# A change to a kernel

A Trainium2 kernel in Tile for eight cores. Each change is traced through the code before it is run; then its result is given, and at the end why.

## The inputs

From the reference program:

~~~python
kernel_name = 'mk_flamingo_gated_d1_seqx_r4_378b94'
~~~

The reference program's inputs, by name, type and shape, before any split over the cores:

~~~text
x: bfloat16 [16, 256, 256]
ctx_1024: bfloat16 [16, 256, 256]
g_xattn: bfloat16 [1]
g_ffn: bfloat16 [1]
L0_xattn_gamma_media: bfloat16 [256]
L0_xattn_beta_media: bfloat16 [256]
L0_xattn_gamma_lat: bfloat16 [256]
L0_xattn_beta_lat: bfloat16 [256]
L0_xattn_Wq: bfloat16 [256, 1024]
L0_xattn_bq: bfloat16 [1024]
L0_xattn_Wkv: bfloat16 [256, 2048]
L0_xattn_bkv: bfloat16 [2048]
L0_xattn_Wo: bfloat16 [1024, 256]
L0_xattn_bo: bfloat16 [256]
L0_ffn_Wg: bfloat16 [256, 8]
L0_ffn_bg: bfloat16 [8]
L0_ffn_W1: bfloat16 [8, 256, 1024]
L0_ffn_b1: bfloat16 [8, 1024]
L0_ffn_W2: bfloat16 [8, 1024, 256]
L0_ffn_b2: bfloat16 [8, 256]
~~~

## The kernel

This version passes the check below.

~~~python
import numpy as np
from concourse import bass, mybir
from concourse.libnrt import PhysicalAddress, get_dma_mask_from_physical, logical_to_physical_core_id
AF = mybir.ActivationFunctionType
OP = mybir.AluOpType
AX = mybir.AxisListType
BF = mybir.dt.bfloat16
F32 = mybir.dt.float32
F16 = mybir.dt.float16
I32 = mybir.dt.int32
EN = mybir.EngineType
EPS = 1e-5
RMAX = 1e18
H, DH, D, INNER, E, F = 8, 128, 256, 1024, 8, 1024
def input_shard_spec():
    s = (("core_a", "core_b", "hbm"), None, None)
    return {"x": s, "ctx_1024": s}
def kernel(tc, ins, outs):
    nc = tc.nc
    ins = {k: v[(slice(None),) * len(v.shape)] for k, v in ins.items()}
    out = outs[0][:, :, :]
    consts_np = np.concatenate([np.eye(128), np.triu(np.ones((128, 128)), 1),
                                np.tile(np.arange(8), (128, 1))], axis=1).astype(np.float32)
    consts_d = nc.inline_tensor(consts_np, name="consts_c")
    iota1_d = nc.inline_tensor(np.tile(np.arange(1, 513, dtype=np.float16), (128, 1)), name="iota1_c")
    with (
        tc.sbuf_pool(name="const", bufs=1) as cp,
        tc.sbuf_pool(name="work", bufs=2) as wp,
        tc.psum_pool(name="ps", bufs=3) as ps,
        tc.manual_schedule(),
    ):
        Kern(tc, nc, ins, out, cp, wp, ps, consts_d, iota1_d).run()
class Kern:
    def __init__(self, tc, nc, ins, out, cp, wp, ps, consts_d, iota1_d):
        self.tc, self.nc, self.ins, self.out = tc, nc, ins, out
        self.cp, self.wp, self.ps = cp, wp, ps
        self.consts_d, self.iota1_d = consts_d, iota1_d
        self.only = None
        self.side = []
    def big(self):
        return self.ps.tile([128, 2, 256], F32, name="st", tag="st")
    def od(self):
        return self.ps.tile([128, 512], F32, name="od", tag="od", bufs=2)
    def mm(self, shape, dt=F32):
        if self.only is not None:
            v = self.only[:, 0:int(np.prod(shape[1:]))]
            return v.rearrange("p (a c) -> p a c", a=shape[1]) if len(shape) == 3 else v
        return self.ps.tile(shape, dt, name="mm", tag="mm")
    def load(self):
        nc, cp, ins = self.nc, self.cp, self.ins
        sp, act, pool = nc.sync, nc.scalar, nc.gpsimd
        self.xt = [cp.tile([128, 2, D], BF, name=f"xt{b}") for b in range(2)]
        self.ct = [cp.tile([128, 2, D], BF, name=f"ct{b}") for b in range(2)]
        xv = ins["x"].rearrange("b (n p) d -> b p n d", p=128)
        cv = ins["ctx_1024"].rearrange("b (n p) d -> b p n d", p=128)
        sp.dma_start(out=self.xt[0][:], in_=xv[0])
        act.dma_start(out=self.ct[0][:], in_=cv[0])
        consts = cp.tile([128, 264], F32, name="consts")
        sp.dma_start(out=consts[:], in_=self.consts_d[:])
        self.ident, self.tri, self.iota8 = consts[:, 0:128], consts[:, 128:256], consts[:, 256:264]
        rowsA = cp.tile([128, 128], BF, name="rowsA")
        rowsB = cp.tile([128, 128], BF, name="rowsB")
        nc.vector.memset(rowsA[:], 0.0)
        pool.memset(rowsB[:], 0.0)
        self.R = {}
        r0 = 0
        for nm, n, eng in (("L0_xattn_gamma_media", 2, act), ("L0_xattn_beta_media", 2, pool), ("L0_xattn_gamma_lat", 2, act),
                           ("L0_xattn_beta_lat", 2, pool), ("L0_xattn_bq", 8, act)):
            eng.dma_start(out=rowsA[r0:r0 + n, :], in_=ins[nm].rearrange("(n p) -> n p", p=128))
            self.R[nm] = (0, r0)
            r0 += n
        r0 = 0
        for nm, n in (("L0_ffn_b1", 64), ("L0_ffn_b2", 16), ("L0_xattn_bkv", 16)):
            src = ins[nm]
            src = src.flatten() if len(src.shape) > 1 else src
            pool.dma_start(out=rowsB[r0:r0 + n, :], in_=src.rearrange("(n p) -> n p", p=128))
            self.R[nm] = (1, r0)
            r0 += n
        self.rows = (rowsA, rowsB)
        self.wkv = cp.tile([128, 2, 2 * INNER], BF, name="wkv")
        wkv = ins["L0_xattn_Wkv"].rearrange("(k p) n -> p k n", p=128)
        self.wq = cp.tile([128, 2, INNER], BF, name="wq")
        wq = ins["L0_xattn_Wq"].rearrange("(k p) n -> p k n", p=128)
        sp.dma_start(out=self.wkv[:, :, 0:INNER], in_=wkv[:, :, 0:INNER])
        act.dma_start(out=self.wq[:], in_=wq)
        sp.dma_start(out=self.wkv[:, :, INNER:2 * INNER], in_=wkv[:, :, INNER:2 * INNER])
        sp.dma_start(out=self.xt[1][:], in_=xv[1])
        sp.dma_start(out=self.ct[1][:], in_=cv[1])
        self.wo = cp.tile([128, 8, D], BF, name="wo")
        sp.dma_start(out=self.wo[:], in_=ins["L0_xattn_Wo"].rearrange("(k p) n -> p k n", p=128))
        ga = cp.tile([128, 2], BF, name="ga")
        for i, nm in enumerate(("g_xattn", "g_ffn")):
            sp.dma_start(out=ga[:, i:i + 1], in_=ins[nm].rearrange("(o n) -> o n", o=1).broadcast_to([128, 1]))
        self.bob = cp.tile([128, D], BF, name="bob")
        sp.dma_start(out=self.bob[:], in_=ins["L0_xattn_bo"].rearrange("(o n) -> o n", o=1).broadcast_to([128, D]))
        bg = cp.tile([128, E], BF, name="bg")
        sp.dma_start(out=bg[:], in_=ins["L0_ffn_bg"].rearrange("(o n) -> o n", o=1).broadcast_to([128, E]))
        wg = cp.tile([128, 2, E], BF, name="wg")
        sp.dma_start(out=wg[:], in_=ins["L0_ffn_Wg"].rearrange("(k p) n -> p k n", p=128))
        self.iota1 = cp.tile([128, 512], F16, name="iota1")
        sp.dma_start(out=self.iota1[:], in_=self.iota1_d[:])
        self.w1 = [cp.tile([128, 2, F], BF, name=f"w1_{e}") for e in range(E)]
        self.w2 = [cp.tile([128, 8, D], BF, name=f"w2_{e}") for e in range(E)]
        self.identb = cp.tile([128, 128], BF, name="identb")
        pool.tensor_copy(self.identb[:], self.ident)
        self.trib = cp.tile([128, 128], BF, name="trib")
        pool.tensor_copy(self.trib[:], self.tri)
        self.onesb = cp.tile([128, 128], BF, name="onesb")
        pool.memset(self.onesb[:], 1.0)
        self.wgf = cp.tile([128, 2, E], F32, name="wgf")
        pool.tensor_scalar(self.wgf[:], wg[:], 1.0 / (1.0 + 1e-6), None, OP.mult)
        self.wg = wg
        self.mx = [cp.tile([128, 2, 8], F32, name=f"mx{b}") for b in range(2)]
        self.OH = [cp.tile([128, 2, 2, E], F32, name=f"OH{b}") for b in range(2)]
        self.base = [cp.tile([128, E], F32, name=f"base{b}") for b in range(2)]
        self.bgf = cp.tile([128, E], F32, name="bgf")
        pool.tensor_scalar(self.bgf[:], bg[:], 1.0 / (1.0 + 1e-6), None, OP.mult)
        nc.scalar.preload_act_table_set("natural_log_exp_and_others")
        self.ga = ga
        self.tg = cp.tile([128, 2], F32, name="tg")
        self.cols = [cp.tile([128, 128], F32, name=f"cols{t}") for t in range(2)]
        self.kvT = cp.tile([128, 2, 1024], BF, name="kvT")
        self.vv = cp.tile([128, 8, INNER], BF, name="vv", tag="share")
        self.oT = cp.tile([128, H, 512], BF, name="oT")
        self.xr = cp.tile([128, 4, D], F32, name="xr")
        self.x2 = cp.tile([128, 4, D], F32, name="x2")
        self.yT = [cp.tile([128, 2, 768], BF, name=f"yT{b}") for b in range(2)]
        self.ye = [cp.tile([128, 2, 256], BF, name=f"ye{b}") for b in range(2)]
        self.xnb = [cp.tile([128, 2, D], BF, name=f"xnb{b}") for b in range(2)]
        self.pos1 = [cp.tile([128, 2, E], F32, name=f"pos1_{b}") for b in range(2)]
        self.ci = [cp.tile([128, 16], I32, name=f"ci{b}") for b in range(2)]
        self.bad = [cp.tile([128, 1], I32, name=f"bad{b}") for b in range(2)]
        self.rc = [cp.tile([128, 16], F32, name=f"rc{b}") for b in range(2)]
        self.pw = [[cp.tile([128, 2, 2], F32, name=f"{nm}{b}") for nm in ("w12", "s12")] for b in range(2)]
        self.passes = [(b, e) for b in range(2) for e in range(E)]
        self.regs, self.sr, self.P_, self.xs, self.hT = {}, {}, {}, {}, {}
        self.q, self.k, self.S_, self.PT_, self.O_, self.T_ = {}, {}, {}, {}, {}, {}
    def load_expert(self, i):
        e = i // 2
        w, src = (self.w2[e], "L0_ffn_W2") if i % 2 else (self.w1[e], "L0_ffn_W1")
        self.nc.sync.dma_start(out=w[:], in_=self.ins[src][e].rearrange("(k p) n -> p k n", p=128))
    def col(self, nm, i, n=1):
        t, r0 = self.R[nm]
        return self.cols[t][:, r0 + i:r0 + i + n]
    def front_rest(self):
        yield from self.ln_steps(1)
        yield from self.bo_fold()
        yield from self.center_gate()
    def gap(self, n):
        for _ in range(n):
            yield
    def spawn(self, g):
        if self.only is None:
            self.side.append(g)
        else:
            for _ in g:
                pass
    def tick(self, n=1):
        for _ in range(n):
            while self.side:
                g = self.side.pop(0)
                try:
                    next(g)
                    self.side.append(g)
                    break
                except StopIteration:
                    pass
    def drain(self):
        while self.side:
            self.tick()
    def make_cols(self, t):
        nc = self.nc
        pc = self.mm([128, 128], BF)
        nc.tensor.transpose(pc[:], self.rows[t][:], self.identb[:])
        nc.vector.tensor_copy(self.cols[t][:], pc[:])
    def make_tg(self):
        nc, tg = self.nc, self.tg
        nc.scalar.activation(tg[:], self.ga[:], AF.Exp, scale=2.0)
        nc.vector.tensor_scalar(tg[:], tg[:], 1.0, None, OP.add)
        nc.vector.reciprocal(tg[:], tg[:])
        nc.vector.tensor_scalar(tg[:], tg[:], -2.0, 1.0, OP.mult, OP.add)
    def bo_fold(self):
        nc = self.nc
        bvb = self.wp.tile([128, 8, 128], BF, name="bvb", tag="ys")
        nc.gpsimd.tensor_copy(bvb[:], self.col("L0_xattn_bkv", 8, 8)[:, :, None].broadcast_to([128, 8, 128]))
        yield
        p = self.mm([128, D])
        for h in range(H):
            nc.tensor.matmul(p[:], bvb[:, h, :], self.wo[:, h, :], start=h == 0, stop=h == 7)
        t = self.wp.tile([128, D], F32, name="tbo", tag="r", bufs=6)
        nc.vector.tensor_tensor(t[:], p[:], self.bob[:], OP.add)
        yield
        for n in range(4):
            nc.vector.scalar_tensor_tensor(self.xr[:, n, :], t[:], self.tg[:, 0:1], self.xt[n // 2][:, n % 2, :], OP.mult, OP.add)
            if n % 2:
                yield
    def center_gate(self):
        nc = self.nc
        p = self.mm([128, E])
        for k in range(2):
            nc.tensor.matmul(p[:], self.onesb[:], self.wg[:, k, :], start=k == 0, stop=k == 1)
        nc.vector.scalar_tensor_tensor(self.wgf[:], p[:, None, :].broadcast_to([128, 2, E]), -1.0 / D / (1.0 + 1e-6), self.wgf[:],
                                       OP.mult, OP.add)
        yield
    def ln_steps(self, b):
        nc, wp = self.nc, self.wp
        srcs = [(self.xt[b], 0), (self.xt[b], 1), (self.ct[b], 0), (self.ct[b], 1)]
        mv = wp.tile([128, 4, 2], F32, name="mv4")
        for i, (t, n) in enumerate(srcs):
            st = wp.tile([128, 6], F32, name="st6", bufs=4)
            nc.vector.bn_stats(st[:], t[:, n, :])
            yield
            nc.vector.bn_aggr(mv[:, i, :], st[:])
            yield
        rs = wp.tile([128, 4], F32, name="rs4")
        nc.vector.tensor_scalar(rs[:, 0:2], mv[:, 0:2, 1], 1.0 + EPS, EPS * EPS, OP.mult, OP.add)
        yield
        nc.vector.tensor_scalar(rs[:, 2:4], mv[:, 2:4, 1], EPS, None, OP.add)
        yield
        nc.scalar.activation(rs[:], rs[:], AF.Ln)
        nc.scalar.activation(rs[:], rs[:], AF.Exp, scale=-0.5)
        yield
        xh = wp.tile([128, 4, D], BF, name="xh", tag="xn", bufs=1)
        for i, (t, n) in enumerate(srcs):
            nc.vector.tensor_scalar(xh[:, i, :], t[:, n, :], mv[:, i, 0:1], rs[:, i:i + 1], OP.subtract, OP.mult)
            yield
        pt = self.mm([128, 2, 2, 256], BF)
        for w, nm in enumerate(("lat", "media")):
            for k in range(2):
                for i in range(2):
                    nc.tensor.transpose(pt[:, w, k, i * 128:(i + 1) * 128], xh[:, 2 * w + i, k * 128:(k + 1) * 128], self.identb[:])
        for w, nm in enumerate(("lat", "media")):
            for k in range(2):
                o = b * 512 + (256 if nm == "lat" else 0)
                nc.vector.tensor_scalar(self.kvT[:, k, o:o + 256], pt[:, w, k, :], self.col(f"L0_xattn_gamma_{nm}", k),
                                        self.col(f"L0_xattn_beta_{nm}", k), OP.mult, OP.add)
                yield
    def proj_v(self, b, jt, c):
        nc = self.nc
        p = self.mm([128, 512])
        o = b * 512 + jt * 128
        for k in range(2):
            nc.tensor.matmul(p[:], self.kvT[:, k, o:o + 128], self.wkv[:, k, INNER + c * 512:INNER + (c + 1) * 512],
                             start=k == 0, stop=k == 1)
        dst = self.vv[:, 4 * b + jt, c * 512:(c + 1) * 512]
        if jt % 2 == 0 or (b and c):
            nc.scalar.copy(dst, p[:])
        else:
            nc.vector.tensor_copy(dst, p[:])
        self.tick()
    def kproj(self, u):
        nc = self.nc
        b, h = divmod(u, 8)
        k_ = self.wp.tile([128, 512], BF, name="k", bufs=4)
        p = self.mm([128, 512])
        for k in range(2):
            nc.tensor.matmul(p[:], self.wkv[:, k, h * 128:(h + 1) * 128], self.kvT[:, k, b * 512:(b + 1) * 512],
                             start=k == 0, stop=k == 1)
        nc.vector.tensor_copy(k_[:], p[:])
        self.k[u] = k_
        self.tick(3)
    def qproj(self, u):
        nc = self.nc
        b, h = divmod(u, 8)
        q = self.wp.tile([128, 256], BF, name="q", bufs=4)
        p = self.mm([128, 512])
        for k in range(2):
            nc.tensor.matmul(p[:, 0:256], self.wq[:, k, h * 128:(h + 1) * 128], self.kvT[:, k, b * 512 + 256:(b + 1) * 512],
                             start=k == 0, stop=k == 1)
        nc.scalar.activation(q[:], p[:, 0:256], AF.Identity, bias=self.col("L0_xattn_bq", h))
        self.q[u] = q
    def score(self, u, hf):
        nc = self.nc
        q, k_ = self.q[u], self.k[u]
        if hf == 0:
            self.PT_[u] = self.wp.tile([128, 4, 256], BF, name="PT", bufs=4)
        PT = self.PT_[u]
        s = self.big()
        for j in range(2):
            jt = 2 * hf + j
            nc.tensor.matmul(s[:, j, :], k_[:, jt * 128:(jt + 1) * 128], q[:], start=True, stop=True)
        nc.scalar.activation(PT[:, 2 * hf:2 * hf + 2, :], s[:], AF.Exp, scale=DH ** -0.5)
    def add1(self, u):
        t1 = self.wp.tile([128, 2, 256], BF, name="t1", bufs=2)
        PT = self.PT_[u]
        (self.nc.gpsimd if u < 14 else self.nc.vector).tensor_tensor(t1[:], PT[:, 0:2, :], PT[:, 2:4, :], OP.add)
        self.T_[u] = t1
    def add2(self, u):
        t1 = self.T_.pop(u)
        t2 = self.wp.tile([128, 256], BF, name="t2", bufs=2)
        self.nc.vector.tensor_tensor(t2[:], t1[:, 0, :], t1[:, 1, :], OP.add)
        self.S_[u] = t2
        self.tick(2)
    def av(self, u):
        nc = self.nc
        b, h = divmod(u, 8)
        PT, t2 = self.PT_.pop(u), self.S_.pop(u)
        o = self.od()
        nc.tensor.matmul(o[:, 256:512], self.onesb[:], t2[:], start=True, stop=True)
        for j in range(4):
            nc.tensor.matmul(o[:, 0:256], self.vv[:, 4 * b + j, h * 128:(h + 1) * 128], PT[:, j, :], start=j == 0, stop=j == 3)
        r = self.wp.tile([128, 256], F32, name="r", tag="r", bufs=6)
        nc.scalar.activation(r[:], o[:, 256:512], AF.Ln)
        self.O_[u] = (o, r)
        self.tick(2)
    def rexp(self, u):
        b, h = divmod(u, 8)
        r = self.O_[u][1]
        self.nc.scalar.activation(r[:], r[:], AF.Exp, scale=-1.0)
        self.nc.sync.dma_start(out=self.rc[b][16 * h:16 * h + 16, :], in_=r[0:1, :])
    def norm(self, u):
        b, h = divmod(u, 8)
        o, r = self.O_.pop(u)
        self.nc.vector.tensor_tensor(self.oT[:, h, b * 256:(b + 1) * 256], o[:, 0:256], r[:], OP.mult)
        self.tick(2)
    def project_out(self, n):
        nc = self.nc
        p = self.mm([128, D])
        for h in range(H):
            nc.tensor.matmul(p[:], self.oT[:, h, n * 128:(n + 1) * 128], self.wo[:, h, :], start=h == 0, stop=h == 7)
        nc.vector.scalar_tensor_tensor(self.x2[:, n, :], p[:], self.tg[:, 0:1], self.xr[:, n, :], OP.mult, OP.add)
    def newton(self, rs, v):
        nc, wp = self.nc, self.wp
        nc.vector.tensor_scalar(rs[:].bitcast(I32), v[:].bitcast(I32), -0.5, 1597463007.0, OP.mult, OP.add)
        yield
        nt = wp.tile([128, 2], F32, name="nt2")
        for _ in range(3):
            nc.vector.scalar_tensor_tensor(nt[:], rs[:], -0.5, rs[:], OP.mult, OP.mult)
            yield
            nc.vector.tensor_tensor(nt[:], nt[:], v[:], OP.mult)
            yield
            nc.vector.scalar_tensor_tensor(rs[:], nt[:], 1.5, rs[:], OP.add, OP.mult)
            yield
    def route(self, b):
        nc, wp = self.nc, self.wp
        x2 = self.x2
        mv = wp.tile([128, 2, 2], F32, name="mv2")
        t = self.mm([128, 2, 256])
        for i in range(2):
            st = wp.tile([128, 6], F32, name="st6", bufs=4)
            nc.vector.bn_stats(st[:], x2[:, 2 * b + i, :])
            yield
            for k in range(2):
                nc.tensor.transpose(t[:, k, i * 128:(i + 1) * 128], x2[:, 2 * b + i, k * 128:(k + 1) * 128], self.ident)
            nc.vector.bn_aggr(mv[:, i, :], st[:])
            yield
        xT = wp.tile([128, 2, 256], F32, name="xT", bufs=1)
        nc.scalar.copy(xT[:], t[:])
        v = wp.tile([128, 2], F32, name="ve2")
        nc.vector.tensor_scalar(v[:], mv[:, :, 1], EPS, None, OP.add)
        yield
        rs = wp.tile([128, 2], F32, name="rs2")
        if b == 0:
            nc.scalar.activation(rs[:], v[:], AF.Ln)
            yield from self.gap(2)
            nc.scalar.activation(rs[:], rs[:], AF.Exp, scale=-0.5)
            yield from self.gap(2)
        else:
            yield from self.newton(rs, v)
        g = self.mm([128, 2, E])
        for i in range(2):
            for k in range(2):
                nc.tensor.matmul(g[:, i, :], xT[:, k, i * 128:(i + 1) * 128], self.wgf[:, k, :], start=k == 0, stop=k == 1)
        gs = wp.tile([128, 2, E], F32, name="gs")
        for i in range(2):
            nc.vector.scalar_tensor_tensor(gs[:, i, :], g[:, i, :], rs[:, i:i + 1], self.bgf[:], OP.mult, OP.add)
            yield
        mx, OH, base = self.mx[b], self.OH[b], self.base[b]
        ix = wp.tile([128, 2, 8], mybir.dt.uint32, name="ix")
        for i in range(2):
            nc.vector.max(mx[:, i, :], gs[:, i, :])
            yield
        for i in range(2):
            nc.vector.max_index(ix[:, i, :], mx[:, i, :], gs[:, i, :])
            yield
        ixf = wp.tile([128, 2, 2], F32, name="ixf")
        nc.vector.tensor_copy(ixf[:], ix[:, :, 0:2])
        yield
        nc.vector.tensor_tensor(OH[:], self.iota8[:, None, None, :].broadcast_to([128, 2, 2, E]),
                                ixf[:, :, :, None].broadcast_to([128, 2, 2, E]), OP.is_equal)
        yield
        M = wp.tile([128, 2, E], BF, name="M")
        nc.vector.tensor_tensor(M[:], OH[:, :, 0, :], OH[:, :, 1, :], OP.add)
        yield
        for i in range(2):
            nc.vector.tensor_scalar(self.xnb[b][:, i, :], x2[:, 2 * b + i, :], mv[:, i, 0:1], rs[:, i:i + 1], OP.subtract, OP.mult)
            yield
        C = self.mm([128, 3, E])
        for i in range(2):
            nc.tensor.matmul(C[:, 2, :], self.onesb[:], M[:, i, :], start=i == 0, stop=i == 1)
        nc.tensor.matmul(C[:, 0, :], self.trib[:], M[:, 0, :], start=True, stop=True)
        nc.tensor.matmul(C[:, 1, :], self.onesb[:], M[:, 0, :], start=True, stop=False)
        nc.tensor.matmul(C[:, 1, :], self.trib[:], M[:, 1, :], start=False, stop=True)
        ci = self.ci[b]
        N = wp.tile([128, E], F32, name="N")
        nc.vector.tensor_copy(N[:], C[:, 2, :])
        yield
        nc.vector.tensor_scalar(ci[:, 0:E], C[:, 2, :], 1.0, None, OP.max)
        yield
        inc = wp.tile([128, E], F32, name="inc")
        nc.vector.tensor_tensor_scan(inc[:], self.onesb[:, 0:E], N[:], 0.0, OP.mult, OP.add)
        yield
        nc.vector.scalar_tensor_tensor(self.pos1[b][:], C[:, 0:2, :], 1.0, M[:], OP.add, OP.mult)
        yield
        nc.vector.tensor_tensor(ci[:, 8:16], inc[:], N[:], OP.subtract)
        yield
        nc.vector.tensor_tensor(base[:], inc[:], N[:], OP.subtract)
        yield
    def pairs(self, b):
        nc, wp = self.nc, self.wp
        mx, OH, base = self.mx[b], self.OH[b], self.base[b]
        dw = wp.tile([128, 2], F32, name="dw")
        nc.vector.tensor_tensor(dw[:], mx[:, :, 0], mx[:, :, 1], OP.subtract)
        yield
        w12 = self.pw[b][0]
        nc.scalar.activation(dw[:], dw[:], AF.Tanh, scale=0.5)
        sl = wp.tile([128, 2, E], F32, name="sl")
        nc.vector.tensor_tensor(sl[:], self.pos1[b][:], base[:, None, :].broadcast_to([128, 2, E]), OP.add)
        yield
        nc.vector.tensor_scalar(w12[:, :, 0], dw[:], 0.5, 0.5, OP.mult, OP.add)
        yield
        so = wp.tile([128, 2, 2, E], F32, name="so")
        nc.vector.tensor_tensor(so[:], OH[:], sl[:, :, None, :].broadcast_to([128, 2, 2, E]), OP.mult)
        yield
        nc.vector.tensor_scalar(w12[:, :, 1], dw[:], -0.5, 0.5, OP.mult, OP.add)
        yield
        nc.vector.tensor_reduce(self.pw[b][1][:], so[:], AX.X, OP.add)
        yield
        nc.vector.tensor_scalar(w12[:], w12[:], self.tg[:, 1:2], None, OP.mult)
        yield
    def check_denominators(self, b):
        nc, wp = self.nc, self.wp
        good = wp.tile([128, 2, 16], F32, name="good")
        nc.vector.tensor_scalar(good[:, 0, :], self.rc[b][:], RMAX, None, OP.is_le)
        yield
        nc.vector.tensor_scalar(good[:, 1, :], self.rc[b][:], 1.0 / RMAX, None, OP.is_ge)
        yield
        nc.vector.tensor_tensor(good[:, 0, :], good[:, 0, :], good[:, 1, :], OP.mult)
        yield
        gsum = wp.tile([128, 1], F32, name="gsum")
        nc.vector.tensor_reduce(gsum[:], good[:, 0, :], AX.X, OP.add)
        yield
        gb = wp.tile([128, 1], BF, name="gb")
        nc.vector.tensor_copy(gb[:], gsum[:])
        yield
        p = self.mm([128, 1])
        nc.tensor.matmul(p[:], self.onesb[:], gb[:], start=True, stop=True)
        nc.vector.tensor_scalar(self.bad[b][:], p[:], 2047.5, None, OP.is_lt)
        yield
    def make_Pw(self, pw):
        nc, wp = self.nc, self.wp
        w12, s12 = pw
        Ps = wp.tile([128, 2, 512], BF, name="Ps")
        for i in range(2):
            Pw = wp.tile([128, 2, 512], BF, name="Pw", bufs=1)
            for c in range(2):
                nc.gpsimd.tensor_scalar(Pw[:, c, :], self.iota1[:], s12[:, i, c:c + 1], w12[:, i, c:c + 1], OP.is_equal, OP.mult)
            nc.gpsimd.tensor_tensor(Ps[:, i, :], Pw[:, 0, :], Pw[:, 1, :], OP.add)
        return Ps
    def load_regs(self, b):
        nc = self.nc
        _, vals = nc.values_load_multi_w_load_instructions(
            self.ci[b][0:1, 0:E], engines=[EN.PE, EN.Activation, EN.DVE], min_val=1, max_val=256,
            skip_runtime_bounds_check_because="counts over 256 tokens, clamped to at least 1")
        _, bases = nc.values_load_multi_w_load_instructions(
            self.ci[b][0:1, E:2 * E], engines=[EN.DVE], min_val=0, max_val=512,
            skip_runtime_bounds_check_because="exclusive sums of counts that add up to 512")
        return vals, bases
    def moves(self, j):
        nc = self.nc
        b, e = self.passes[j]
        n = self.regs[b][0][e]
        par = 2 * (j % 4)
        r = {}
        one, two, same = [(1, n)], [(1, n), (256, 2)], [(0, n)]
        for nm, eng, shapes in (("pe", nc.tensor, (one, same)), ("a", nc.scalar, (one, two)), ("v", nc.vector, (one, two))):
            r[nm], r[nm + "2"] = eng.shape_register(par), eng.shape_register(par + 1)
            eng.move_shape([r[nm], r[nm + "2"]], list(shapes))
        return r
    def safe_softmax(self, b):
        nc, wp = self.nc, self.wp
        scale = DH ** -0.5
        self.only = self.ps.tile([128, 512], F32, name="mm", tag="mm")
        pt = self.ps.tile([128, 4, 256], BF, name="st", tag="st")
        o = self.od()
        q = wp.tile([128, 256], BF, name="q", bufs=4)
        k_ = wp.tile([128, 512], BF, name="k", bufs=4)
        P = wp.tile([128, 2, 256], BF, name="Pf", tag="t1")
        PT = wp.tile([128, 4, 256], BF, name="PT", bufs=4)
        nm = wp.tile([128, 1], F32, name="nm", bufs=1)
        sm = wp.tile([128, 1], F32, name="sm", bufs=1)
        t, r0 = self.R["L0_xattn_bq"]
        with self.tc.For_i(0, H) as h:
            hs = bass.ds(h * 128, 128)
            s = self.mm([128, 512])
            for k in range(2):
                nc.tensor.matmul(s, self.wkv[:, k, hs], self.kvT[:, k, b * 512:(b + 1) * 512], start=k == 0, stop=k == 1)
            nc.vector.tensor_copy(k_[:], s)
            for k in range(2):
                nc.tensor.matmul(s[:, 0:256], self.wq[:, k, hs], self.kvT[:, k, b * 512 + 256:(b + 1) * 512], start=k == 0, stop=k == 1)
            nc.vector.tensor_scalar(q[:], s[:, 0:256], self.cols[t][:, bass.ds(h + r0, 1)], None, OP.add)
            for it in range(2):
                nc.tensor.matmul(s, q[:, it * 128:(it + 1) * 128], k_[:], start=True, stop=True)
                nc.vector.tensor_reduce(nm[:], s, AX.X, OP.max, negate=True)
                nc.vector.tensor_scalar(nm[:], nm[:], scale, None, OP.mult)
                nc.scalar.activation(P[:], s.rearrange("p (a c) -> p a c", a=2), AF.Exp, bias=nm[:], scale=scale, accum_out=sm[:])
                nc.vector.reciprocal(sm[:], sm[:])
                nc.vector.tensor_scalar(P[:], P[:], sm[:], None, OP.mult)
                for j in range(4):
                    nc.tensor.transpose(pt[:, j, it * 128:(it + 1) * 128], P[:, j // 2, (j % 2) * 128:(j % 2 + 1) * 128], self.identb[:])
            nc.vector.tensor_copy(PT[:], pt[:])
            for j in range(4):
                nc.tensor.matmul(o[:, 0:256], self.vv[:, 4 * b + j, hs], PT[:, j, :], start=j == 0, stop=j == 3)
            nc.vector.tensor_copy(self.oT[:, bass.ds(h, 1), b * 256:(b + 1) * 256].rearrange("p a c -> p (a c)"), o[:, 0:256])
        self.project_out(2 * b)
        self.project_out(2 * b + 1)
        for _ in self.route(b):
            pass
        if b:
            nc.scalar.preload_act_table_set("silu_and_others")
        self.only = None
    def guard(self, b):
        nc = self.nc
        _, (bad,) = nc.values_load_multi_w_load_instructions(
            self.bad[b][0:1, 0:1], min_val=0, max_val=1, skip_runtime_bounds_check_because="a comparison's result")
        with self.tc.If(bad != 0, preferred_fallthrough_block=True):
            self.safe_softmax(b)
    def onehot(self, j):
        nc, wp = self.nc, self.wp
        b, e = self.passes[j]
        r = self.sr[j] = self.moves(j)
        P = self.P_[j] = wp.tile([128, 2, 256], BF, name="Pm", bufs=3)
        for i in range(2):
            nc.vector.tensor_scalar(P[:, i, :].shape_from_register(r["v"]), self.iota1[:, 0:256].shape_from_register(r["v"]),
                                    self.pos1[b][:, i, e:e + 1], None, OP.is_equal)
            self.tick()
    def gather(self, j):
        nc, wp = self.nc, self.wp
        b, e = self.passes[j]
        r, P = self.sr[j], self.P_.pop(j)
        xg = self.mm([128, 2, 256])
        for k in range(2):
            for i in range(2):
                nc.tensor.matmul(xg[:, k, :].shape_from_register(r["pe"]), self.xnb[b][:, i, k * 128:(k + 1) * 128],
                                 P[:, i, :].shape_from_register(r["pe"]), start=i == 0, stop=i == 1)
        xs = self.xs[j] = wp.tile([128, 2, 256], BF, name="xs", bufs=2)
        nc.vector.tensor_copy(xs[:].shape_from_register(r["v2"]), xg[:].shape_from_register(r["v2"]))
        self.tick()
    def up(self, j):
        nc, wp = self.nc, self.wp
        b, e = self.passes[j]
        r, xs = self.sr[j], self.xs.pop(j)
        hT = self.hT[j] = wp.tile([128, 8, 256], BF, name="hT", bufs=2)
        t, r0 = self.R["L0_ffn_b1"]
        for g in range(4):
            p = self.big()
            fold = g % 2 == 1
            for q in range(2):
                m = 2 * g + q
                o = p[:, q, :]
                if fold:
                    row = r0 + e * 8 + m
                    nc.tensor.matmul(o.shape_from_register(r["pe"]), self.rows[t][:],
                                     self.identb[:, row:row + 1].broadcast_to([128, 256]).shape_from_register(r["pe2"]), start=True, stop=False)
                for k in range(2):
                    nc.tensor.matmul(o.shape_from_register(r["pe"]), self.w1[e][:, k, m * 128:(m + 1) * 128],
                                     xs[:, k, :].shape_from_register(r["pe"]), start=k == 0 and not fold, stop=k == 1)
            if fold:
                nc.scalar.activation(hT[:, 2 * g:2 * g + 2, :].shape_from_register(r["a2"]), p[:].shape_from_register(r["a2"]), AF.Silu)
            else:
                for q in range(2):
                    m = 2 * g + q
                    nc.scalar.activation(hT[:, m, :].shape_from_register(r["a"]), p[:, q, :].shape_from_register(r["a"]), AF.Silu,
                                         bias=self.col("L0_ffn_b1", e * 8 + m))
            yield
    def down(self, j):
        nc = self.nc
        b, e = self.passes[j]
        r, hT = self.sr[j], self.hT.pop(j)
        ye = self.ye[j % 2]
        o = self.od()
        for dm in range(2):
            y = o[:, dm * 256:(dm + 1) * 256]
            for m in range(8):
                nc.tensor.matmul(y.shape_from_register(r["pe"]), self.w2[e][:, m, dm * 128:(dm + 1) * 128],
                                 hT[:, m, :].shape_from_register(r["pe"]), start=m == 0, stop=m == 7)
                if m == 3 or (m == 7 and dm == 0):
                    yield
        for dm in range(2):
            y = o[:, dm * 256:(dm + 1) * 256]
            nc.vector.tensor_scalar(ye[:, dm, :].shape_from_register(r["v"]), y.shape_from_register(r["v"]),
                                    self.col("L0_ffn_b2", e * 2 + dm), None, OP.add)
            self.tick()
        nc.vector.tensor_copy(self.yT[b][:, :, bass.ds(self.regs[b][1][e], 256)], ye[:])
        self.tick()
        yield
    def ffn_pass(self, j, prev=True, ahead=True, hooks={}, late=False):
        up = self.up(j)
        dn = self.down(j - 1) if prev else iter(())
        for g in range(4):
            if late and g == 0:
                self.onehot(j + 1)
            next(up)
            next(dn, None)
            if g == (2 if late else 1) and ahead:
                self.gather(j + 1)
            if g == 2 and ahead and j + 2 < len(self.passes) and not (j + 2 == E):
                self.onehot(j + 2)
            self.tick(3)
            if g in hooks:
                hooks[g]()
        for _ in up:
            pass
        for _ in dn:
            pass
    def ptrans(self, Ps):
        nc, wp = self.nc, self.wp
        pt = self.mm([128, 4, 256], BF)
        for c in range(4):
            for i in range(2):
                nc.tensor.transpose(pt[:, c, i * 128:(i + 1) * 128], Ps[:, i, c * 128:(c + 1) * 128], self.identb[:])
        PsT = wp.tile([128, 4, 256], BF, name="PsT")
        nc.vector.tensor_copy(PsT[:], pt[:])
        return PsT
    def combine(self, b, PsT):
        nc, wp = self.nc, self.wp
        yT = self.yT[b]
        pt = self.mm([128, 4, 256], BF)
        for c in range(4):
            for k in range(2):
                nc.tensor.transpose(pt[:, c, k * 128:(k + 1) * 128], yT[:, k, c * 128:(c + 1) * 128], self.identb[:])
        ys = wp.tile([128, 4, 256], BF, name="ys", tag="ys")
        for c in range(2):
            (nc.scalar.copy if b and c == 0 else nc.vector.tensor_copy)(ys[:, 2 * c:2 * c + 2, :], pt[:, 2 * c:2 * c + 2, :])
        mine = self.cp.tile([128, 2, D], BF, name=f"mine{b}")
        yield
        for i in range(2):
            p = self.mm([128, 512])
            for c in range(4):
                nc.tensor.matmul(p[:, 0:D], PsT[:, c, i * 128:(i + 1) * 128], ys[:, c, :], start=c == 0, stop=c == 3)
            nc.vector.tensor_tensor(mine[:, i, :], p[:, 0:D], self.x2[:, 2 * b + i, :], OP.add)
        self.send(b, mine)
        yield
    def send(self, b, mine):
        tc, nc = self.tc, self.nc
        if b == 0:
            self.every = self.cp.tile([128, 2, 8, 2, D], BF, name="every", tag="share")
            nc.gpsimd.memset(self.every[:].rearrange("p b r n d -> p (b r n d)").bitcast(mybir.dt.uint32), 0)
        every = self.every[:, b]
        with tc.collective(replica_groups=[list(range(8))], shared_outs=[every], sems=1, alternate_barrier_sems=True) as cc:
            (recv,) = cc.sems
            for arm in tc.SwitchCoreId([EN.Pool], n=128):
                rank = arm.logical % 8
                first = arm.logical - rank
                root = PhysicalAddress.from_phys(logical_to_physical_core_id(first, 0))
                if rank:
                    mask = get_dma_mask_from_physical(arm.pa.phys, root.phys)
                    cc.remote_dma(every[:, rank], mine[:], remote_sem=recv, pid=root.pnc, routing_id=root.rid, dma_engine_mask=mask)
                else:
                    cc.wait_entry_barrier(synchronizes=[every])
                    total = sum(get_dma_mask_from_physical(logical_to_physical_core_id(first + r, 0), root.phys).bit_count() for r in range(1, 8))
                    cc.wait_inc(recv, total, acquire=[every])
        ov = self.out.rearrange("(r c) (n p) d -> c p r n d", c=2, p=128)
        nc.sync.dma_start(out=ov[b][:, 0], in_=mine[:])
        for n in range(2):
            nc.sync.dma_start(out=ov[b][:, 1:8, n, :], in_=every[:, 1:8, n, :])
    def run(self):
        nc = self.nc
        self.load()
        for b in range(2):
            nc.gpsimd.memset(self.yT[b][:].rearrange("p k n -> p (k n)").bitcast(mybir.dt.uint32), 0)
            nc.gpsimd.memset(self.ye[b][:].rearrange("p k n -> p (k n)").bitcast(mybir.dt.uint32), 0)
        def step(*gens):
            for g in gens:
                next(g, None)
        ln0 = self.ln_steps(0)
        for _ in range(14):
            step(ln0)
        self.make_cols(0)
        for _ in ln0:
            pass
        vq = [(0, jt, c) for c in range(2) for jt in range(4)] + [(1, jt, c) for c in range(2) for jt in range(4)]
        for u in range(-3, 16):
            if u + 3 < 16:
                self.load_expert(u + 3)
            if u >= 0:
                self.add2(u)
            if 0 <= u + 1 < 16:
                self.add1(u + 1)
            if 0 <= u + 2 < 16:
                self.score(u + 2, 0)
            if u >= 1:
                self.rexp(u - 1)
            if 0 <= u + 2 < 16:
                self.score(u + 2, 1)
            if u + 3 < 16:
                self.kproj(u + 3)
            if u >= 1:
                self.norm(u - 1)
            if u + 3 < 16:
                self.qproj(u + 3)
            for _ in range(0 if u == -3 else 2 if u < 0 else 1):
                if vq:
                    self.proj_v(*vq.pop(0))
            if u >= 0:
                self.av(u)
            if u == -2:
                self.make_tg()
                self.make_cols(1)
                self.side.append(self.front_rest())
            if u == 4:
                pass
            if u == 8:
                self.drain()
                self.project_out(0)
                self.project_out(1)
                self.side.append(self.route(0))
            if u == 10:
                self.side.append(self.check_denominators(0))
            if u == 13:
                self.drain()
                self.guard(0)
            if u == 14:
                self.regs[0] = self.load_regs(0)
                self.onehot(0)
        self.onehot(1)
        self.gather(0)
        self.rexp(15)
        nc.scalar.preload_act_table_set("silu_and_others")
        PsT, Ps, comb = {}, {}, []
        self.norm(15)
        self.side.append(self.pairs(0))
        def more():
            self.project_out(2)
            self.project_out(3)
            self.side.append(self.route(1))
        def tr(b):
            PsT[b] = self.ptrans(Ps[b])
        for j in range(2 * E):
            hooks = {}
            if j == 0:
                hooks[1] = more
            if j == 1:
                Ps[0] = self.make_Pw(self.pw[0])
            if j == 3:
                self.side.append(self.check_denominators(1))
            if j == E - 1:
                self.drain()
                self.guard(1)
                self.regs[1] = self.load_regs(1)
                self.side.append(self.pairs(1))
                hooks[0] = lambda: tr(0)
            if j == E:
                Ps[1] = self.make_Pw(self.pw[1])
            if j == E + 1:
                c0 = self.combine(0, PsT[0])
                hooks[2] = lambda: next(c0)
            if j == E + 2:
                hooks[2] = lambda: next(c0)
            if j == 2 * E - 1:
                hooks[1] = lambda: tr(1)
            self.ffn_pass(j, prev=j > 0, ahead=j + 1 < 2 * E, hooks=hooks, late=j == E - 1)
        for _ in self.down(2 * E - 1):
            pass
        for _ in self.combine(1, PsT[1]):
            pass
~~~

## The check

Each version is built for the chip and then run in the instruction-level simulator with its race detector on. The run must end, and the outputs must be finite and agree with the reference within bounds. A version can fail by a data race, a semaphore race, a deadlock, NaN or inf, wrong values, a read of memory that it has not written, or a refusal by the build. The simulator fills memory that was never written with NaN and refuses most reads of bytes that still belong to an earlier tile. Tile gives a tile its slot at its first write; tiles of one tag take their slots in the order in which the code first writes them, while other ready work may be reordered; a deadlock over slots is found when the kernel is built.

## Change 1, to the kernel above

~~~diff
--- before.py
+++ after.py
@@ -133,6 +133,7 @@
         self.rc = [cp.tile([128, 16], F32, name=f"rc{b}") for b in range(2)]
         self.pw = [[cp.tile([128, 2, 2], F32, name=f"{nm}{b}") for nm in ("w12", "s12")] for b in range(2)]
         self.passes = [(b, e) for b in range(2) for e in range(E)]
+        self.parts, self.Ps = {}, {}
         self.regs, self.sr, self.P_, self.xs, self.hT = {}, {}, {}, {}, {}
         self.q, self.k, self.S_, self.PT_, self.O_, self.T_ = {}, {}, {}, {}, {}, {}
     def load_expert(self, i):
@@ -258,7 +259,7 @@
                              start=k == 0, stop=k == 1)
         nc.vector.tensor_copy(k_[:], p[:])
         self.k[u] = k_
-        self.tick(3)
+        self.tick(2)
     def qproj(self, u):
         nc = self.nc
         b, h = divmod(u, 8)
@@ -290,7 +291,7 @@
         t2 = self.wp.tile([128, 256], BF, name="t2", bufs=2)
         self.nc.vector.tensor_tensor(t2[:], t1[:, 0, :], t1[:, 1, :], OP.add)
         self.S_[u] = t2
-        self.tick(2)
+        self.tick()
     def av(self, u):
         nc = self.nc
         b, h = divmod(u, 8)
@@ -302,7 +303,7 @@
         r = self.wp.tile([128, 256], F32, name="r", tag="r", bufs=6)
         nc.scalar.activation(r[:], o[:, 256:512], AF.Ln)
         self.O_[u] = (o, r)
-        self.tick(2)
+        self.tick()
     def rexp(self, u):
         b, h = divmod(u, 8)
         r = self.O_[u][1]
@@ -319,6 +320,14 @@
         for h in range(H):
             nc.tensor.matmul(p[:], self.oT[:, h, n * 128:(n + 1) * 128], self.wo[:, h, :], start=h == 0, stop=h == 7)
         nc.vector.scalar_tensor_tensor(self.x2[:, n, :], p[:], self.tg[:, 0:1], self.xr[:, n, :], OP.mult, OP.add)
+    def project_part(self, n):
+        p = self.parts[n] = self.mm([128, 512])
+        for h in range(H - 1):
+            self.nc.tensor.matmul(p[:, 0:D], self.oT[:, h, n * 128:(n + 1) * 128], self.wo[:, h, :], start=h == 0, stop=False)
+    def project_rest(self, n):
+        nc, p, h = self.nc, self.parts.pop(n), H - 1
+        nc.tensor.matmul(p[:, 0:D], self.oT[:, h, n * 128:(n + 1) * 128], self.wo[:, h, :], start=False, stop=True)
+        nc.vector.scalar_tensor_tensor(self.x2[:, n, :], p[:, 0:D], self.tg[:, 0:1], self.xr[:, n, :], OP.mult, OP.add)
     def newton(self, rs, v):
         nc, wp = self.nc, self.wp
         nc.vector.tensor_scalar(rs[:].bitcast(I32), v[:].bitcast(I32), -0.5, 1597463007.0, OP.mult, OP.add)
@@ -385,6 +394,7 @@
         for i in range(2):
             nc.vector.tensor_scalar(self.xnb[b][:, i, :], x2[:, 2 * b + i, :], mv[:, i, 0:1], rs[:, i:i + 1], OP.subtract, OP.mult)
             yield
+        yield from self.gap(6 if b else 2)
         C = self.mm([128, 3, E])
         for i in range(2):
             nc.tensor.matmul(C[:, 2, :], self.onesb[:], M[:, i, :], start=i == 0, stop=i == 1)
@@ -427,6 +437,7 @@
         nc.vector.tensor_reduce(self.pw[b][1][:], so[:], AX.X, OP.add)
         yield
         nc.vector.tensor_scalar(w12[:], w12[:], self.tg[:, 1:2], None, OP.mult)
+        self.Ps[b] = self.make_Pw(self.pw[b])
         yield
     def check_denominators(self, b):
         nc, wp = self.nc, self.wp
@@ -516,8 +527,7 @@
         self.project_out(2 * b + 1)
         for _ in self.route(b):
             pass
-        if b:
-            nc.scalar.preload_act_table_set("silu_and_others")
+        nc.scalar.preload_act_table_set("silu_and_others")
         self.only = None
     def guard(self, b):
         nc = self.nc
@@ -606,7 +616,7 @@
                 self.gather(j + 1)
             if g == 2 and ahead and j + 2 < len(self.passes) and not (j + 2 == E):
                 self.onehot(j + 2)
-            self.tick(3)
+            self.tick(2)
             if g in hooks:
                 hooks[g]()
         for _ in up:
@@ -717,41 +727,35 @@
                 self.side.append(self.route(0))
             if u == 10:
                 self.side.append(self.check_denominators(0))
-            if u == 13:
-                self.drain()
-                self.guard(0)
-            if u == 14:
-                self.regs[0] = self.load_regs(0)
-                self.onehot(0)
+        for n in (2, 3):
+            self.project_part(n)
+        self.drain()
+        self.rexp(15)
+        nc.scalar.preload_act_table_set("silu_and_others")
+        PsT = {}
+        self.guard(0)
+        self.norm(15)
+        for n in (2, 3):
+            self.project_rest(n)
+        self.regs[0] = self.load_regs(0)
+        self.onehot(0)
         self.onehot(1)
         self.gather(0)
-        self.rexp(15)
-        nc.scalar.preload_act_table_set("silu_and_others")
-        PsT, Ps, comb = {}, {}, []
-        self.norm(15)
+        self.side.append(self.route(1))
         self.side.append(self.pairs(0))
-        def more():
-            self.project_out(2)
-            self.project_out(3)
-            self.side.append(self.route(1))
         def tr(b):
-            PsT[b] = self.ptrans(Ps[b])
+            PsT[b] = self.ptrans(self.Ps[b])
         for j in range(2 * E):
             hooks = {}
-            if j == 0:
-                hooks[1] = more
-            if j == 1:
-                Ps[0] = self.make_Pw(self.pw[0])
             if j == 3:
                 self.side.append(self.check_denominators(1))
-            if j == E - 1:
+            if j == E - 2:
                 self.drain()
                 self.guard(1)
+            if j == E - 1:
                 self.regs[1] = self.load_regs(1)
                 self.side.append(self.pairs(1))
                 hooks[0] = lambda: tr(0)
-            if j == E:
-                Ps[1] = self.make_Pw(self.pw[1])
             if j == E + 1:
                 c0 = self.combine(0, PsT[0])
                 hooks[2] = lambda: next(c0)
~~~

### Trace

1. The diff, hunk by hunk.
   - `load`: adds the dicts `self.parts` and `self.Ps`; no memory.
   - `kproj` ticks 3 to 2, `add2` 2 to 1, `av` 2 to 1: fewer side steps are emitted per `u`.
   - `project_part` / `project_rest`: one PSUM tag "mm" tile per `n`, seven matmuls now and the eighth later, reading `oT`, `wo`, `xr` and `tg`, writing `x2`.
   - `route`: adds `gap(6 if b else 2)` before `C`.
   - `pairs`: calls `make_Pw` (tags "Ps", "Pw") and stores `self.Ps[b]`.
   - `safe_softmax`: preloads the silu table set for both `b`.
   - `ffn_pass`: tick 3 to 2.
   - `run`: guard(0), `load_regs(0)` and `onehot(0)` move after the loop; `rexp(15)` and the silu preload precede the guard; `norm(15)`, the rests and `route(1)` come before `pairs(0)`; guard(1) moves to j = 6; the later `make_Pw` calls go.

2. Do fewer ticks leave `kvT` of batch 1 unwritten when it is first read? `front_rest` is appended at the end of u = -2. `ln_steps(1)` yields 8 times for statistics, 2 for `rs`, 1 after Ln/Exp, 4 for `xh` and 4 for the `kvT` writes: 19. Ticks at u = -1: `kproj` 2 plus two `proj_v` = 4. At u = 0: 1 + 2 + 1 + 1 = 5, total 9. From u = 1 `norm` adds 2, so 7 per trip: 16 after u = 1, 23 after u = 2. The 19th step is emitted during u = 2. `vq` loses two items at u = -2, two at -1, then one per trip, so batch 1 is first projected at u = 4; `kproj(8)` runs at u = 5. The writes precede both reads with a trip to spare.

3. `bo_fold` (4 yields) and `center_gate` (1) bring the generator to 24, reached early in u = 3; `drain()` at u = 8 precedes `project_out(0)`, which reads `xr`. That order holds independently of the count.

4. Slots of "mm": 3 banks, beside 3 for "st" and 2 for "od", 8 in all. The two parts hold two of three until `project_rest`. Could `route(0)` still hold `C` open, with `check_denominators(0)` wanting a fourth tile? `route(0)` is appended after u = 8. Ticks at u = 9 and 10: 7 each, so it stands at 14. Then both generators alternate over 7 (u = 11), 6 (u = 12, `vq` empty), then 4, 4, 4 = 25 ticks. The check takes 6 yields, the route 6 in the same span, then the remaining 13 go to the route: 33 available. The yields of `route(0)` are 4 + 1 + 4 + 2 + 2 + 2 + 1 + 1 + 1 + 2 + gap 2 + 6 = 28. Both generators have finished before `project_part(2)`; the following `drain()` emits nothing new. No fourth tile is asked for there.

5. Inside guard(0) the branch takes one "mm" tile as `self.only`, and `mm()` then returns views of it, so `project_out` and `route` in the branch take none. Live: part 2, part 3, `only` = 3 of 3. "od": `O_[15]` holds one, the branch's `o` the second; `O_[14]` was popped by `norm(14)` at u = 15. "st": all scores have been consumed. "q", "k", "PT" and "t1" were last read by `score(15)`, `av(15)` and `add2(15)`, all earlier in program order. It fits exactly, with nothing waiting on a later release.

6. Does the accumulation left open across the branch survive? `start=h == 0, stop=False` for h = 0..6, then `start=False, stop=True`. The Trainium skill's PSUM page says a first matmul clears bits only in its own bank and written quadrants, and that a later one without it adds where the bit is set. Each part has its own bank for its whole life, and the branch writes three other banks, so the partial sums stay. The output is 256 fp32 columns of one bank, a legal size.

7. Sources of the parts. `project_part` reads `oT[:, 0..6, 256:512]`, written by `norm(8)` to `norm(14)`; the last is emitted in u = 15. Head 7 comes from `norm(15)`, placed after the guard and before `project_rest`. The branch for b = 0 writes only columns 0..255 of `oT` and rows 0, 1 of `x2`, so neither half of the sum is disturbed.

8. Activation tables. The silu set is preloaded before guard(0), while the branch uses Exp and Ln. Could Silu afterwards meet another set? The ScalarE page states that the compiler places a load before every activation that needs one, and the branch now ends with the silu preload for either `b`; both paths leave the same set. `rexp(15)` precedes the preload.

9. Registers and routing of batch 0. `load_regs(0)` comes after the guard, so corrected `ci` values are read; `onehot(0)`, `onehot(1)` and `gather(0)` follow, reading `pos1[0]` and `xnb[0]`. `gather(0)` takes an "mm" tile after both parts were read by the `x2` operation.

10. `route(1)` starts after `project_rest`, so `x2[2]` and `x2[3]` are written. In passes 0 to 5 it holds at most one of `t`, `g`, `C`; `gather`'s `xg` and the check's `p` each open and close within one call, so a slot always returns. `gap(6)` opens nothing. `pairs(0)` takes no "mm" tile.

11. guard(1) at j = 6: `check_denominators(1)` was appended at j = 3, and `drain()` finishes it, so `bad[1]` is written. Live shape registers belong to passes 5, 6 and 7, at pairs 2, 4 and 6: distinct, and the branch calls no `moves`. Pass 5 has ended, so "mm", "st" and "od" are free; `down(5)` opens its tile in pass 6. `vv` is still intact because `every`, which shares its tag, is first written in `send(0)` during pass 10. `onehot(8)` is skipped at j = 6 and issued late in j = 7, after `load_regs(1)`.

12. `Ps`: is the name filled before `ptrans`? `pairs(0)` is fully drained at j = 6, and `tr(0)` runs in j = 7. `pairs(1)`, 8 yields, is appended at j = 7 and has every tick of eight passes before `tr(1)` in j = 15. "Ps" has two slots for two tiles, and "Pw" is reused serially on Pool after its add. `make_Pw` is emitted after the last write of `w12` and after `tensor_reduce` into `s12`. Its operands are in SBUF, legal for GpSimd.

13. Weighing. No fault followed from any step. The riskiest new access is the open sum in two "mm" banks across guard(0), using all three slots; it closes because `route(0)` needs 28 steps of 33 and `if self.only is not None` keeps the branch to one tile. What stays uncertain is how the builder treats a PSUM tile held over the conditional, though `O_[15]` is carried over it in the same way. The forecast is a pass.

Verdict before the run: it passes the check (chance of passing: 87 in 100).

### Result

The version passed the check.

## Why change 1 passed

A near version read memory that it had not written, or went out of bounds:

~~~text
concourse.bass_interp.WorkerFailure: Worker process crashed during simulation: 1 (exit code 1), 2 (exit code 1), 3 (exit code 1), 4 (exit code 1), 5 (exit code 1), 6 (exit code 1), 7 (exit code 1), 8 (exit code 1)
Worker 1 raised RuntimeError: Attempt to read data for sbuf tensor s120_201 (id: 71) accessed memory that's uninitialized
(The other workers' errors are in this exception's `raised`, and on stderr.)
~~~

From that version to this one:

~~~diff
--- before.py
+++ after.py
@@ -134,5 +134,5 @@
         self.pw = [[cp.tile([128, 2, 2], F32, name=f"{nm}{b}") for nm in ("w12", "s12")] for b in range(2)]
         self.passes = [(b, e) for b in range(2) for e in range(E)]
-        self.parts = {}
+        self.parts, self.Ps = {}, {}
         self.regs, self.sr, self.P_, self.xs, self.hT = {}, {}, {}, {}, {}
         self.q, self.k, self.S_, self.PT_, self.O_, self.T_ = {}, {}, {}, {}, {}, {}
@@ -438,4 +438,5 @@
         yield
         nc.vector.tensor_scalar(w12[:], w12[:], self.tg[:, 1:2], None, OP.mult)
+        self.Ps[b] = self.make_Pw(self.pw[b])
         yield
     def check_denominators(self, b):
@@ -732,5 +733,5 @@
         self.rexp(15)
         nc.scalar.preload_act_table_set("silu_and_others")
-        PsT, Ps, comb = {}, {}, []
+        PsT = {}
         self.guard(0)
         self.norm(15)
@@ -744,9 +745,7 @@
         self.side.append(self.pairs(0))
         def tr(b):
-            PsT[b] = self.ptrans(Ps[b])
+            PsT[b] = self.ptrans(self.Ps[b])
         for j in range(2 * E):
             hooks = {}
-            if j == 1:
-                Ps[0] = self.make_Pw(self.pw[0])
             if j == 3:
                 self.side.append(self.check_denominators(1))
@@ -758,6 +757,4 @@
                 self.side.append(self.pairs(1))
                 hooks[0] = lambda: tr(0)
-            if j == E:
-                Ps[1] = self.make_Pw(self.pw[1])
             if j == E + 1:
                 c0 = self.combine(0, PsT[0])
~~~

The easiest place to break is where the one-hot weights are built from `w12` and `s12`. The code's own emission order decides it: a read emitted before the write that fills the tile sees unwritten bytes.

The change appends `self.side.append(self.route(1))` before `self.side.append(self.pairs(0))`, and `tick` alternates them. Pass 0 gives 11 ticks: 8 from `self.tick(2)`, 1 from `gather(1)` and 2 from `onehot(2)`. Of these, `route(1)` takes 6 and `pairs(0)` takes 5. The sixth of its 7 steps is the `tensor_reduce` into `self.pw[b][1][:]`.

The near version called `Ps[0] = self.make_Pw(self.pw[0])` at `j == 1`, so it read `s12` for batch 0 before that step and `w12` before the gate multiply. The message's `s120_201` fits the tile name built by `f"{nm}{b}"`, with `s12` and 0.

Here `self.Ps[b] = self.make_Pw(self.pw[b])` stands after both writes inside `pairs`, whatever the tick count. The earlier passing kernel was protected by timing: `pairs(0)` ran alone for 7 ticks before `more` appended `route(1)`.

On a chip. No chip run of this version is shown, and a pass in the simulator leaves that open.

The trace in hindsight. The forecast was right. Step 12 decided it: `make_Pw` is emitted after the last write of `w12` and after the reduce into `s12`, and the drain at j = 6 precedes `tr(0)`.

Step 12 is false in "`pairs(1)`, 8 yields": the generator has 7. The conclusion stands.

Step 13 ranks the PSUM sum held open across `guard(0)` as the riskiest access, but the near version broke at the one-hot weights. The counts of steps 2, 3 and 4 recount correctly: 19 steps, 24 steps, and 28 of 33 ticks.

The pass settles, for this build, step 13's doubt about a PSUM tile held over the conditional.

To carry over. When side generators are reordered or given fewer ticks, recount how many steps each has emitted before any consumer placed at a fixed pass. A consumer emitted inside the generator, after its last write, does not depend on that count.
